# A change to a kernel

A Trainium2 kernel in raw Bass for eight cores. Each change is traced through the code before it is run; then its result is given, and at the end why.

## The inputs

From the reference program:

~~~python
kernel_name = 'mk_seq_postln_d1_jaxref_1024_9d717e'
def setup_inputs(seed: int = 0):
    np.random.seed(seed)
    _w = jnp.asarray
    def _L0_attn_setup():
        import jax, jax.numpy as jnp
        import numpy as np
        import math
        NUM_RFS = 1024
        DIM = 1024
        OUT_DIM = 1024
        B, S = (4, 2048)
        def _rfs(xw, ab, AB, gs):
            dot_products = jnp.einsum('...d,rd->...r', xw, ab[:, None] * gs)
            correction = (0.5 * jnp.sum(xw * xw, axis=-1))[..., None] * (ab * ab)
            return 1.0 / math.sqrt(NUM_RFS) * AB * jnp.exp(dot_products - correction)
        key = jax.random.key(seed)
        k1, k2, k3, k4 = jax.random.split(key, 4)
        x = jax.random.normal(k1, (B, S, DIM), dtype=jnp.float32) * 0.03
        input_weights = jax.random.normal(k2, (OUT_DIM, DIM), dtype=jnp.float32) * 0.03
        xis = jax.random.uniform(k3, (NUM_RFS,), dtype=jnp.float32) * 0.5
        proj_matrix = jax.random.normal(k4, (NUM_RFS, DIM), dtype=jnp.float32)
        return {'x': x, 'input_weights': input_weights, 'xis': xis, 'proj_matrix': proj_matrix}
    _L0_attn_in = _L0_attn_setup()
    def _L0_ffn_setup():
        import jax, jax.numpy as jnp
        import numpy as np
        DIM = 1024
        HIDDEN = 3072
        SCALE = 1.0 / 127.0
        def _dequant(w_int, dtype):
            return w_int.astype(dtype) * jnp.asarray(SCALE, dtype)
        key = jax.random.key(seed)
        k_x, k_g, k_u, k_d = jax.random.split(key, 4)
        x = jax.random.normal(k_x, (4, 2048, DIM), dtype=jnp.float32)
        w_gate = jax.random.randint(k_g, (HIDDEN, DIM), -127, 128, dtype=jnp.int32)
        w_up = jax.random.randint(k_u, (HIDDEN, DIM), -127, 128, dtype=jnp.int32)
        w_down = jax.random.randint(k_d, (DIM, HIDDEN), -127, 128, dtype=jnp.int32)
        return {'x': x, 'w_gate': w_gate, 'w_up': w_up, 'w_down': w_down}
    _L0_ffn_in = _L0_ffn_setup()
    _d = {
        "L0_attn_x": _L0_attn_in["x"],
        "L0_attn_input_weights": _L0_attn_in["input_weights"],
        "L0_attn_xis": _L0_attn_in["xis"],
        "L0_attn_proj_matrix": _L0_attn_in["proj_matrix"],
        "L0_ffn_w_gate": _L0_ffn_in["w_gate"],
        "L0_ffn_w_up": _L0_ffn_in["w_up"],
        "L0_ffn_w_down": _L0_ffn_in["w_down"],
    }
    _x0 = _d["L0_attn_x"]
    _d["L0_attn_x"] = jax.random.normal(jax.random.fold_in(jax.random.key(seed), 1), (2, 8192, 1024), dtype=_x0.dtype)
    del _x0
    return _d
~~~

## The kernel

This version passes the check below. Parts that the changes do not touch are left out, as marked.

~~~python
import math
import numpy as np
import ml_dtypes
import concourse.bass as bass
import concourse.mybir as mybir
from concourse.bass_utils import run_bass_kernel_spmd
F32 = mybir.dt.float32
BF16 = mybir.dt.bfloat16
I8 = mybir.dt.int8
AF = mybir.ActivationFunctionType
OP = mybir.AluOpType
NCORES = 8
D = 1024
H = 3072
T = 2048
TILE = 512
NT = T // TILE
NM = T // 128
DK = D // 128
RC = D // 128
HC = H // 128
HP = HC // 2
LN32 = math.log(32.0)
KB = 1024
SLOT = 7 * 1024
SBUF0 = 16512
A_BLOCK = {1: 4, 2: 5, 3: 0, 4: 1, 5: 6, 6: 3, 7: 2}
B_BLOCK = {1: 4, 2: 0, 3: 2, 4: 3, 5: 1, 6: 6, 7: 5}
SUM_OF = {6: (0, 2, OP.add), 4: (0, 1, OP.add), 5: (3, 1, OP.add),
          3: (3, 0, OP.subtract), 2: (2, 1, OP.subtract)}
SUMS = (6, 4, 5, 3, 2)
BEHIND = {3: 5, 2: 6}
def places(keys):
    return {k: n + 1 for n, k in enumerate(keys)}
FEAT_PARTS = [
    (0, (0, 1, 2, 3), (0, 1, 2, 3)), (0, (4, 5), (4, 5)),
    (1, (0, 1, 2, 3), (6, 7, 0, 1)), (1, (4, 5), (2, 3)),
    (0, (6, 7), (4, 5)), (1, (6, 7), (6, 7)),
    (2, (0, 1, 2, 3), (0, 1, 2, 3)), (2, (4, 5, 6, 7), (4, 5, 6, 7)),
    (3, (0, 1, 2, 3), (0, 1, 2, 3)),
]
FEAT_END = (3, (4, 5, 6, 7), (4, 5, 6, 7))
FEAT = places([(t, rc) for t, rcs, _ in FEAT_PARTS for rc in rcs] + [("w", rc) for rc in range(RC)]
              + [(FEAT_END[0], rc) for rc in FEAT_END[1]])
IDLE = {0: 8, 2: 2, 4: 4, 6: 9}
ON_ACT = range(7, NM - 1)
X_TODO = {8: (0, 5, 3), 9: (0, 4, 6), 10: (0, 2), 11: (1, 5, 3), 12: (1, 4, 6), 13: (1, 2)}
X_DVE = places([(0, X_TODO[i][0], o) for i in X_TODO for o in X_TODO[i][1:]] + [(1, 1, o) for o in (5, 3, 4)])
X_POOL = places([(1, 0, o) for o in (5, 3, 4, 6, 2)] + [(1, 1, o) for o in (6, 2)])
ORDER = list(range(1, HP)) + [0]
UNITS = [(0, 0), (1, 0), (0, 1), (1, 1)] + [(n, pr) for n in range(2, HP) for pr in range(2)]
END = len(UNITS) - 1
GATE_PE = places((4, 5, 1, 6, 2, 3, 7))
GATE_DVE = {0: places(("e1", "e2", "w1", "w2", "w3", "e3")),
            1: {k: 6 + v for k, v in places(("e1", "e2", "w1", "h21", "w2", "w3", "h12", "e3")).items()}}
GATE_ACT = {0: places(("c4", "g21", "g12", "g22", "g11")), 1: {"c4": 6}}
STAGES = 12
SEQ = (4, 5, 1, 3, 7, 2, 6)
S_SUMS = places([(0, 6), (0, 4), (0, 2), (0, 5), (0, 3), (1, 6), (1, 4), (1, 2), (1, 5), (1, 3)])
ADDS = places([(pr, k, m, z) for pr in range(2) for k in SEQ for m in range(4)
               for z in {4: (21,), 5: (12, 11), 1: (11,), 3: (12,), 7: (11,), 2: (21,), 6: (22,)}[k]])
POOLS = places([(pr, k, m, j) for pr in range(2) for k in SEQ for m in range(4)
                for j in range({5: 1, 1: 3, 3: 1, 2: 1}.get(k, 0))])
SQUARES = places([(pr, k, m) for pr in range(2) for k in (3, 7, 2, 6) for m in range(4)])
NORMS = places([(pr, row, m) for pr in range(2) for row in range(2) for m in range(4)])
def build_nc():
    nc = bass.Bass("TRN2", target_bir_lowering=False)
    xfm_h = nc.dram_tensor("xfm", [128, NT * 4096], F32, kind="ExternalInput")
    xtok_h = nc.dram_tensor("xtok", [T, D], F32, kind="ExternalInput")
    projT_h = nc.dram_tensor("projT", [128, 8192], F32, kind="ExternalInput")
    iwT_h = nc.dram_tensor("iwT", [128, 8192], F32, kind="ExternalInput")
    wgu_h = nc.dram_tensor("wgu", [128, HC * 2048], I8, kind="ExternalInput")
    wd_h = nc.dram_tensor("wd", [128, HC * 1024], I8, kind="ExternalInput")
    t_hbm = nc.dram_tensor("t_hbm", [128, 7, 6144], BF16, kind="Internal")
    x1_hbm = nc.dram_tensor("x1_hbm", [T, D], BF16, kind="Internal")
    xisc_h = nc.dram_tensor("xisc", [128, DK], F32, kind="ExternalInput")
    out_h = nc.dram_tensor("out", [T, D], F32, kind="ExternalOutput")
    def at(name, kb, cols, dt):
        return nc.alloc_sbuf_tensor_at(name, [128, cols], dt, offset=SBUF0 + int(kb * KB))
    mhalf = at("mhalf", 0.5, 128, BF16)
    xisc = at("xisc_sb", 1, DK, F32)
    biasx = at("biasx", 1.0625, DK, F32)
    lnst = at("lnst", 1.125, 8 * 8, F32)
    lnst2 = at("lnst2", 1.375, 8 * 16, F32)
    spare = at("spare", 1.875, DK, F32)
    proj = at("proj", 2, 8192, BF16)
    iw = at("iw", 18, 8192, BF16)
    xf = at("xf", 34, NT * 4096, BF16)
    wt = at("wt", 66, 8192, BF16)
    raw = at("raw", 82, 2 * 1024, F32)
    fe = at("fe", 82, NT * 4096, BF16)
# ... lines 92 to 108 left out
    zd = at("zd", 2, 8 * 1024, F32)
    tbuf = [at(f"tbuf{i}", kb, 6144, BF16) for i, kb in enumerate((154, 34, 178))]
    sbuf = [at(f"sbuf{i}", kb, 6144, BF16) for i, kb in enumerate((46, 166))]
    xres = at("xres", 190, 8 * 1024, BF16)
    junk2 = at("junk2", 206, 512, BF16)
    P = nc.alloc_psum_tensor("P", [128, 8 * 512], F32)
    sem = nc.alloc_semaphore
    raw_in = [sem(f"raw_in{i}") for i in range(2)]
    xis_in = sem("xis_in")
    xf_in = {(t, k): sem(f"xf_in{t}{k}") for t in range(NT) for k in range(4) if (t, k) != (0, 0)}
    pj_in = {(g, k): sem(f"pj_in{g}{k}") for g in range(2) for k in range(4) if (g, k) != (0, 0)}
    iw_in = [sem(f"iw_in{k}") for k in range(4)]
    stage_in = [sem(f"stage_in{b}") for b in range(2)]
    stage_out = [sem(f"stage_out{s}") for s in range(5)]
    ring_in = [sem(f"ring_in{s}") for s in range(2)]
    xt_in = [sem(f"xt_in{s}") for s in range(4)]
    x1_out = [sem(f"x1_out{s}") for s in range(4)]
    x1_turn = [sem(f"x1_turn{s}") for s in range(4)]
    t_in = [sem(f"t_in{b}") for b in range(3)]
    xr_in = {(row, m): sem(f"xr_in{row}{m}") for row in range(2) for m in range(4)}
    z_out = {(row, m): sem(f"z_out{row}{m}") for row in range(2) for m in range(4)}
    end_out = [sem(f"end_out{c}") for c in range(2)]
    mm_feat, mm_sx, mm_sw, mm_attn, mm_gate, mm_down = [
        sem(n) for n in ("mm_feat", "mm_sx", "mm_sw", "mm_attn", "mm_gate", "mm_down")]
    v_init, v_x0, v_bias, v_sq, v_arg, v_z, v_stat, v_x1, v_xsum, v_gate, v_ssum, v_add, v_var, v_apply = [
        sem(n) for n in ("v_init", "v_x0", "v_bias", "v_sq", "v_arg", "v_z", "v_stat", "v_x1", "v_xsum",
                         "v_gate", "v_ssum", "v_add", "v_var", "v_apply")]
    a_pj0, a_sx, a_sqw, a_sw, a_exp, a_root, a_x1, a_gate, a_sqz, a_rstd = [
        sem(n) for n in ("a_pj0", "a_sx", "a_sqw", "a_sw", "a_exp", "a_root", "a_x1", "a_gate", "a_sqz", "a_rstd")]
    g_stage, g_ring, g_xsum, g_mult, g_add = [sem(n) for n in ("g_stage", "g_ring", "g_xsum", "g_mult", "g_add")]
    def bank(b, n=1):
        return P[:, b * 512:(b + n) * 512]
    def x1_done(i):
        if i in ON_ACT:
            return a_x1, 2 * (i - ON_ACT[0] + 1)
        return v_x1, (i if i < ON_ACT[0] else ON_ACT[0]) + 1
    def x1_turned(i):
        return x1_turn[i % 4], 16 * (i // 4 + 1)
    def x1_stored(i):
        return x1_out[i % 4], 16 * (i // 4 + 1)
    def x_block(pr, i):
        if i < 4:
            row, col = ((0, 0), (1, 1), (0, 1), (1, 0))[i]
            o = (2 * pr + col) * 4096 + row * 2048
            return x1t[:, o:o + 2048]
        o = (pr * 3 + i - 4) * 2048
        return xsum[:, o:o + 2048]
    def x_half(pr, h, i):
        return x_block(pr, i).rearrange("p (dk n) -> p dk n", dk=4)[:, :, h * 256:(h + 1) * 256]
    def x_half_tokens(pr, h):
        return [8 * pr + 4 * t + 2 * h + m for t in range(2) for m in range(2)]
    def x_sum(e, pr, h, o):
        i, j, op = SUM_OF[o]
        return e.tensor_tensor(x_half(pr, h, o), x_half(pr, h, i), x_half(pr, h, j), op)
    def x_summed(pr, h, o):
        return (v_xsum, X_DVE[pr, h, o]) if (pr, h, o) in X_DVE else (g_xsum, X_POOL[pr, h, o])
    def stage_buf(s):
        return s % 2 if s < 4 else 0
    def stage_loaded(s):
        return stage_in[stage_buf(s)], 16 * ((s // 2 + 1) if s < 4 else s - 1)
    def stage_stored(s):
        return (stage_out[s], 16) if s < 4 else (stage_out[4], 16 * (s - 3))
    def stage_store(e, s):
        b = stage[stage_buf(s)]
        return e.dma_start(t_hbm[:, :, s * 512:(s + 1) * 512],
                           b[:, :].rearrange("p (k n) -> p k n", k=7)).then_inc(stage_stored(s)[0], 16)
    def ring_block(s, i, lo=0, hi=1024):
        return ring[:, s * SLOT + i * 1024 + lo:s * SLOT + i * 1024 + hi]
    def ring_loaded(n):
        return ring_in[n % 2], 16 * (n // 2 + 1)
    def ring_summed(n, w, o):
        return 10 * n + 5 * w + SUMS.index(o) + 1
    def hslot(s, half, tile):
        o = s * 4096 + half * 2048 + tile * 512
        return hact[:, o:o + 512]
    def gate_pe(u, w, k):
        return 14 * u + 7 * w + GATE_PE[k]
    def gate_dve(u, w, what):
        return 14 * u + GATE_DVE[w][what]
    def gate_act(u, w, what):
        return 6 * u + GATE_ACT[w][what]
    def gate_bufs(u, w):
        par = w * 2 + u % 2
        return ebuf[:, par * 512:(par + 1) * 512], wbuf[:, par * 512:(par + 1) * 512]
    def gate_slots(u):
        n, pr = UNITS[u]
        return {(i, j): hslot(ORDER[n], i, 2 * pr + j) for i in range(2) for j in range(2)}
    def h_block(pr, i):
        row, col = ((0, 0), (1, 1), (0, 1), (1, 0))[i]
        return hact[:, :].rearrange("p (s h t n) -> p s h t n", s=HP, h=2, t=4)[:, :, col, 2 * pr + row, :]
    S_BUF = {6: 0, 4: 1, 5: 0}
    def s_view(pr, o):
        if o < 4:
            return h_block(pr, o)
        return sbuf[S_BUF[o]][:, :].rearrange("p (s n) -> p s n", s=HP)
    def zrow(pr, row, m):
        if pr == 0:
            o = m * 2048 + row * 1024
            return zd[:, o:o + 1024].rearrange("p (c n) -> p c n", c=2)
        seg = zh[:, :].rearrange("p (s g n) -> p s g n", s=HP, g=4)
        if row == 0:
            return seg[:, 4 + 2 * m:6 + 2 * m, 2, :]
        o = m * 2048 + 1024
        return zh[:, o:o + 2 * 1024 - 512].rearrange("p (c n) -> p c n", c=3)[:, 0:3:2, :]
    def zq(pr, row, col, m):
        return zrow(pr, row, m)[:, col, :]
    def xr(row, m):
        o = row * 4096 + m * 1024
        return xres[:, o:o + 1024]
    def lcol(row, m, j):
        c = 16 * (4 * row + m) + j
        return lnst2[:, c:c + 1]
    def down_pe(i, m):
        return 4 * i + m + 1
    def applied(pr, row, m):
        return NORMS[pr, row, m]
    def sync_program(e):
# ... lines 226 to 228 left out
        def load_xt(i):
            e.dma_start(xtok[:, (i % 4) * 1024:(i % 4 + 1) * 1024],
                        xtok_h[i * 128:(i + 1) * 128, :]).then_inc(xt_in[i % 4], 16)
        def x1_away(i):
            t, m = divmod(i, 4)
            o = (i % 4) * 1024
            dst = x1t[:, t * 4096:(t + 1) * 4096].rearrange("p (dk n) -> p dk n", dk=DK)[:, :, m * 128:(m + 1) * 128]
            e.wait_ge(*x1_done(i))
            e.dma_start_transpose(dst, x1k[:, o:o + 1024]).then_inc(x1_turn[i % 4], 16)
            e.dma_start(x1_hbm[i * 128:(i + 1) * 128, :], x1k[:, o:o + 1024]).then_inc(x1_out[i % 4], 16)
# ... lines 239 to 241 left out
        for i in range(NM):
# ... lines 243 to 245 left out
            if i == 1:
                e.wait_ge(mm_feat, len(FEAT))
            if 0 < i <= ON_ACT[0]:
                x1_away(i - 1)
# ... lines 250 to 255 left out
        def load_xr(pr, row, m):
            i = 8 * pr + 4 * row + m
            e.dma_start(xr(row, m), x1_hbm[i * 128:(i + 1) * 128, :]).then_inc(xr_in[row, m], 16)
        def load_t(i):
            e.dma_start(tbuf[i % 3][:, :], t_hbm[:, B_BLOCK[SEQ[i % 7]], :]).then_inc(t_in[i % 3], 16)
# ... lines 261 to 277 left out
        def store(pr, row, m):
            i = 8 * pr + 4 * row + m
            e.wait_ge(v_apply, applied(pr, row, m))
            e.dma_start(out_h[i * 128:(i + 1) * 128, :].rearrange("p (c n) -> p c n", c=2),
                        zrow(pr, row, m)).then_inc(z_out[row, m], 16)
        for i in range(14):
            pr, k = i // 7, SEQ[i % 7]
            if i + 3 < 14:
                if k in (7, 6):
                    for m in range(2):
                        store(pr, 0 if k == 7 else 1, m)
                e.wait_ge(mm_down, down_pe(i, 3))
                load_t(i + 3)
                if k in (7, 6):
# ... lines 292 to 296 left out
            if (pr, k) == (0, 3):
                for m in range(4):
                    e.wait_ge(g_add, POOLS[0, 1, m, 2])
                    load_xr(1, 1, m)
                    load_xr(1, 0, m)
        for m in range(3):
            store(1, 1, m)
        i = NM - 1
        e.wait_ge(v_apply, applied(1, 1, 3))
        e.dma_start(out_h[i * 128:(i + 1) * 128, 0:512], zq(1, 1, 0, 3)).then_inc(end_out[0], 16)
        for row in range(2):
            for m in range(4):
                e.wait_ge(z_out[row, m], 16 if (row, m) == (1, 3) else 32)
        for c in range(2):
            e.wait_ge(end_out[c], 16)
    def gpsimd_program(e):
        def load_x(t, k):
            o = t * 4096 + k * 1024
            e.dma_start(xf[:, o:o + 1024], xfm_h[:, o:o + 1024]).then_inc(xf_in[t, k], 16)
        def load_pj(g, k):
            o = g * 4096 + k * 1024
            e.dma_start(proj[:, o:o + 1024], projT_h[:, o:o + 1024]).then_inc(pj_in[g, k], 16)
# ... lines 319 to 332 left out
        def stage_load(s):
            b = stage_buf(s)
            e.dma_start(stage[b][:, 0:2048], wd_h[:, s * 2048:(s + 1) * 2048]).then_inc(stage_in[b], 16)
        def stage_sums(s):
            b = stage[stage_buf(s)]
            e.wait_ge(*stage_loaded(s))
            for o in SUMS:
                i, j, op = SUM_OF[o]
                if o in BEHIND:
                    e.wait_ge(g_stage, 5 * s + SUMS.index(BEHIND[o]) + 1)
                e.tensor_tensor(b[:, o * 512:(o + 1) * 512], b[:, i * 512:(i + 1) * 512],
                                b[:, j * 512:(j + 1) * 512], op).then_inc(g_stage, 1)
        def load_ring(n):
            s = n % 2
            e.dma_start(ring[:, s * SLOT:s * SLOT + 4096],
                        wgu_h[:, ORDER[n] * 4096:(ORDER[n] + 1) * 4096]).then_inc(ring_in[s], 16)
        def ring_sums(n, w):
            if w == 0:
                e.wait_ge(*ring_loaded(n))
            for o in SUMS:
                i, j, op = SUM_OF[o]
                if o in BEHIND:
                    e.wait_ge(g_ring, ring_summed(n, w, BEHIND[o]))
                e.tensor_tensor(*(ring_block(n % 2, x, w * 512, w * 512 + 512) for x in (o, i, j)),
                                op).then_inc(g_ring, 1)
# ... lines 358 to 383 left out
        for u, (n, pr) in enumerate(UNITS):
# ... lines 385 to 387 left out
            e.wait_ge(v_gate, gate_dve(u, 1, "w3"))
            e.tensor_tensor(h[1, 1], wb, h[1, 1], OP.mult).then_inc(g_mult, 1)
            e.wait_ge(v_gate, gate_dve(u, 1, "e3"))
            e.tensor_tensor(h[0, 0], eb, h[0, 0], OP.mult).then_inc(g_mult, 1)
            if pr == 0:
                continue
# ... lines 394 to 404 left out
        def add(pr, k, m, j, out, a, c, op):
            return e.tensor_tensor(out, a, c, op).then_inc(g_add, 1)
        for i in range(14):
            pr, k = i // 7, SEQ[i % 7]
            for m in range(4):
                z11, z12, z21, z22 = [zq(pr, r, c, m) for r in range(2) for c in range(2)]
                x0, x1 = xr(0, m), xr(1, m)
                if k == 5:
                    e.wait_ge(xr_in[0, m], 16 * (pr + 1))
                    e.wait_ge(xr_in[1, m], 16 * (pr + 1))
                    if pr:
                        e.wait_ge(mm_down, down_pe(6, 3))
                        e.wait_ge(v_ssum, S_SUMS[0, 3])
                    else:
                        e.wait_ge(mm_gate, gate_pe(END, 1, 7))
                    add(pr, k, m, 0, z22, x1[:, 512:1024], x0[:, 512:1024], OP.subtract)
                elif k == 1:
                    e.wait_ge(v_add, ADDS[pr, 1, m, 11])
                    e.wait_ge(g_add, POOLS[pr, 5, m, 0])
                    add(pr, k, m, 0, z22, z22, z11, OP.add)
                    e.wait_ge(g_add, POOLS[pr, 1, m, 0])
                    add(pr, k, m, 1, z11, z11, x0[:, 0:512], OP.add)
                    e.wait_ge(g_add, POOLS[pr, 1, m, 1])
                    add(pr, k, m, 2, z11, z11, x1[:, 0:512], OP.subtract)
                elif k == 3:
                    e.wait_ge(v_add, ADDS[pr, 3, m, 12])
                    e.wait_ge(g_add, POOLS[pr, 1, m, 2])
                    add(pr, k, m, 0, z22, z22, z12, OP.add)
                elif k == 2:
                    e.wait_ge(v_add, ADDS[pr, 2, m, 21])
                    e.wait_ge(g_add, POOLS[pr, 3, m, 0])
                    add(pr, k, m, 0, z22, z22, z21, OP.subtract)
    def vector_program(e):
# ... lines 438 to 444 left out
        def norm_x(t):
# ... lines 446 to 448 left out
            for k in range(2):
# ... lines 450 to 455 left out
                x = xf[:, t * 4096 + a:t * 4096 + b]
                e.tensor_tensor(sqx[:, o + a:o + b], x, x, OP.mult).then_inc(v_sq, 1)
                c = o + a
                e.wait_ge(v_sq, 5 * t + 2 * k + 1)
# ... lines 460 to 464 left out
        def feat_args(t, rcs, banks):
            e.wait_ge(a_sx, t + 1)
            o = (t % 2) * 512
            for rc, b in zip(rcs, banks):
                n = FEAT[t, rc]
                s = (n - 1) % 2
                e.wait_ge(mm_feat, n)
                if n > 2:
                    e.wait_ge(a_exp, n - 2)
                e.scalar_tensor_tensor(arg[:, s * 1024:s * 1024 + 512], sbc[:, o:o + 512], xisc[:, rc:rc + 1],
                                       bank(b), OP.mult, OP.add).then_inc(v_arg, 1)
        norm_x(0)
        feat_args(*FEAT_PARTS[0])
# ... lines 478 to 484 left out
        for part in FEAT_PARTS[6:]:
            feat_args(*part)
        e.wait_ge(a_sw, 1)
        for rc in range(RC):
            n = FEAT["w", rc]
            s = (n - 1) % 2
            e.wait_ge(mm_feat, n)
            e.wait_ge(a_exp, n - 2)
            e.scalar_tensor_tensor(arg[:, s * 1024:(s + 1) * 1024], swbc[:, :], xisc[:, rc:rc + 1],
                                   bank((4 + 2 * rc) % 8, 2), OP.mult, OP.add).then_inc(v_arg, 1)
        feat_args(*FEAT_END)
        def x1_apply(i):
            o = (i % 4) * 1024
            c = 8 * (i % 8)
            e.wait_ge(a_root, 3 * i + 3)
            if i == 0:
                e.wait_ge(mm_feat, len(FEAT))
            if i >= 4:
                e.wait_ge(*x1_turned(i - 4))
                e.wait_ge(*x1_stored(i - 4))
            e.tensor_scalar(x1k[:, o:o + 1024], z1[:, (i % 3) * 1024:(i % 3 + 1) * 1024], lnst[:, c + 1:c + 2],
                            lnst[:, c + 6:c + 7], OP.add, OP.mult).then_inc(v_x1, 1)
        def x_sums(pr, h, which):
            for i in x_half_tokens(pr, h):
                e.wait_ge(*x1_turned(i))
            for o in which:
                if o in BEHIND:
                    e.wait_ge(*x_summed(pr, h, BEHIND[o]))
                x_sum(e, pr, h, o).then_inc(v_xsum, 1)
        for i in range(NM):
# ... lines 515 to 520 left out
            e.scalar_tensor_tensor(z1[:, (i % 3) * 1024:(i % 3 + 1) * 1024], bank(2 * (i % 4), 2), 1.0,
                                   xtok[:, (i % 4) * 1024:(i % 4 + 1) * 1024], OP.mult, OP.add,
                                   accum_out=col(0)).then_inc(v_z, 1)
            e.wait_ge(v_z, i + 1)
            e.tensor_scalar_mul(col(1), col(0), -1.0 / D).then_inc(v_stat, 1)
            e.wait_ge(v_stat, 3 * i + 1)
            e.scalar_tensor_tensor(col(2), col(1), -1.0, col(1), OP.mult, OP.mult).then_inc(v_stat, 1)
            e.wait_ge(v_stat, 3 * i + 2)
            e.tensor_scalar_add(col(3), col(2), 1e-5).then_inc(v_stat, 1)
            if 0 < i <= ON_ACT[0]:
                x1_apply(i - 1)
            if i in X_TODO:
                x_sums(0, X_TODO[i][0], X_TODO[i][1:])
        def gate_up(u, w):
# ... lines 535 to 538 left out
            e.wait_ge(mm_gate, gate_pe(u, w, 5))
            e.wait_ge(a_gate, gate_act(u, w, "c4"))
            e.scalar_tensor_tensor(eb, bank(bC), -sc, eb, OP.mult, OP.add).then_inc(v_gate, 1)
            e.wait_ge(mm_gate, gate_pe(u, w, 1))
            e.wait_ge(v_gate, gate_dve(u, w, "e1"))
            e.scalar_tensor_tensor(eb, bank(bA), sc, eb, OP.mult, OP.add).then_inc(v_gate, 1)
            e.wait_ge(mm_gate, gate_pe(u, w, 6))
            e.wait_ge(v_gate, gate_dve(u, w, "e2"))
            if u == 0:
                e.wait_ge(*stage_stored(3))
            if u >= 2:
                if w == 0:
                    e.wait_ge(a_gate, gate_act(u - 2, 0, "g22"))
                else:
                    e.wait_ge(g_mult, 2 * (u - 2) + 1)
            e.scalar_tensor_tensor(wb, bank(bZ), sc, eb, OP.mult, OP.add).then_inc(v_gate, 1)
            if w == 1:
                e.wait_ge(a_gate, gate_act(u, 0, "g11"))
                e.wait_ge(mm_gate, gate_pe(u, w, 2))
                e.scalar_tensor_tensor(h[1, 0], bank(bB), sc, h[1, 0], OP.mult, OP.mult).then_inc(v_gate, 1)
            e.wait_ge(mm_gate, gate_pe(u, w, 3))
            e.wait_ge(v_gate, gate_dve(u, w, "w1"))
            e.scalar_tensor_tensor(wb, bank(bC), sc, wb, OP.mult, OP.add).then_inc(v_gate, 1)
            if w == 0:
                e.wait_ge(a_gate, gate_act(u, 0, "g21"))
            e.wait_ge(v_gate, gate_dve(u, w, "w2"))
            e.scalar_tensor_tensor(wb, bank(bB), -sc, wb, OP.mult, OP.add).then_inc(v_gate, 1)
            if w == 1:
                e.scalar_tensor_tensor(h[0, 1], bank(bC), sc, h[0, 1], OP.mult, OP.mult).then_inc(v_gate, 1)
            e.wait_ge(mm_gate, gate_pe(u, w, 7))
            e.scalar_tensor_tensor(eb, bank(bA), sc, eb, OP.mult, OP.add).then_inc(v_gate, 1)
        for u in range(len(UNITS)):
            gate_up(u, 0)
# ... lines 572 to 576 left out
            if u == 0:
                x_sums(1, 1, (5,))
        def s_sum(pr, o):
            i, j, op = SUM_OF[o]
            if o in BEHIND:
                e.wait_ge(v_ssum, S_SUMS[pr, BEHIND[o]])
            e.tensor_tensor(s_view(pr, o), h_block(pr, i), h_block(pr, j), op).then_inc(v_ssum, 1)
        def add(out, b, sc, other, acc=None):
            if acc is None:
                return e.scalar_tensor_tensor(out, bank(b), sc, other, OP.mult, OP.add).then_inc(v_add, 1)
            return e.scalar_tensor_tensor(out, bank(b), sc, other, OP.mult, OP.add,
                                          accum_out=acc).then_inc(v_add, 1)
        def variance(pr, row, m, early, square_early, add_late):
            n = NORMS[pr, row, m]
            col = lambda j: lcol(row, m, j)
            e.wait_ge(a_sqz, SQUARES[pr, square_early, m])
            e.tensor_scalar(col(4), col(2 + early), 1.0 / D, 1e-5, OP.mult, OP.add).then_inc(v_var, 1)
            e.wait_ge(v_add, add_late)
            e.tensor_scalar(col(5), col(0), col(1), 1.0 / D, OP.add, OP.mult).then_inc(v_var, 1)
            e.tensor_scalar(col(6), col(0), col(1), -1.0 / D, OP.add, OP.mult).then_inc(v_var, 1)
            e.wait_ge(v_var, 4 * n - 1)
            e.scalar_tensor_tensor(col(7), col(6), col(5), col(4), OP.mult, OP.add).then_inc(v_var, 1)
        def apply(pr, row, m):
            z = zrow(pr, row, m)
            e.wait_ge(a_rstd, 2 * NORMS[pr, row, m])
            if row == 0:
                e.wait_ge(g_add, POOLS[pr, 3, m, 0])
            if (pr, row, m) == (1, 1, 3):
                for c in range(2):
                    e.tensor_scalar(z[:, c, :], z[:, c, :], lcol(row, m, 6), lcol(row, m, 9),
                                    OP.add, OP.mult).then_inc(v_apply, 1)
                return
            e.tensor_scalar(z, z, lcol(row, m, 6), lcol(row, m, 9), OP.add, OP.mult).then_inc(v_apply, 1)
        e.wait_ge(g_mult, 2 * (END - 1) + 2)
        e.wait_ge(v_gate, gate_dve(END - 1, 1, "e3"))
        e.wait_ge(mm_gate, gate_pe(END, 1, 7))
        s_sum(0, 6)
        for i in range(14):
            pr, k = i // 7, SEQ[i % 7]
            for m in range(4):
                b = (4 * i + m) % 8
                z11, z12, z21, z22 = [zq(pr, r, c, m) for r in range(2) for c in range(2)]
                x0, x1 = xr(0, m), xr(1, m)
                e.wait_ge(mm_down, down_pe(i, m))
                if k == 4:
                    e.wait_ge(xr_in[1, m], 16 * (pr + 1))
                    add(z21, b, 1.0, x1[:, 0:512])
                elif k == 5:
                    e.wait_ge(xr_in[0, m], 16 * (pr + 1))
                    add(z12, b, 1.0, x0[:, 512:1024])
                    e.wait_ge(v_add, ADDS[pr, 4, m, 21])
                    add(z11, b, -1.0, z21)
                elif k == 1:
                    e.wait_ge(v_add, ADDS[pr, 5, m, 11])
                    add(z11, b, 1.0, z11)
                elif k == 3:
                    e.wait_ge(v_add, ADDS[pr, 5, m, 12])
                    add(z12, b, 1.0, z12, lcol(0, m, 1))
                elif k == 7:
                    e.wait_ge(g_add, POOLS[pr, 1, m, 2])
                    add(z11, b, 1.0, z11, lcol(0, m, 0))
                    variance(pr, 0, m, 1, 3, ADDS[pr, 7, m, 11])
                elif k == 2:
                    e.wait_ge(v_add, ADDS[pr, 4, m, 21])
                    add(z21, b, 1.0, z21, lcol(1, m, 0))
                else:
                    e.wait_ge(g_add, POOLS[pr, 2, m, 0])
                    add(z22, b, 1.0, z22, lcol(1, m, 1))
                    variance(pr, 1, m, 0, 2, ADDS[pr, 6, m, 22])
                if k in (7, 6):
                    if m > 0:
                        apply(pr, 0 if k == 7 else 1, m - 1)
                    if m == 3:
                        apply(pr, 0 if k == 7 else 1, m)
            if k == 4:
                if pr == 1:
                    e.wait_ge(mm_down, down_pe(SEQ.index(1), 3))
                s_sum(pr, 4)
            elif k == 5:
                s_sum(pr, 2)
            elif k == 1:
                e.wait_ge(mm_down, down_pe(7 * pr + SEQ.index(5), 3))
                s_sum(pr, 5)
            elif k == 3:
# ... lines 661 to 664 left out
    def scalar_program(e):
        e.wait_ge(raw_in[1], 16)
        e.activation(proj[:, 0:1024], raw[:, 1024:2048], AF.Copy).then_inc(a_pj0, 1)
        e.wait_ge(v_init, 1)
        e.activation(lnst[:, 8:16], lnst[:, 0:8], AF.Exp)
        e.wait_ge(v_bias, 1)
        def norm_x(t, b):
            c = (t % 2) * 512
            e.wait_ge(mm_sx, t + 1)
            if t >= 2:
                e.wait_ge(v_arg, FEAT[t - 2, 7])
            e.activation(sbc[:, c:c + 512], bank(b), AF.Copy).then_inc(a_sx, 1)
        def square_w(k):
            a, b = k * 2048, (k + 1) * 2048
            e.wait_ge(iw_in[k], 16)
            e.activation(sqw[:, a:b], iw[:, a:b], AF.Square).then_inc(a_sqw, 1)
        def feats(t, rcs):
            for rc in rcs:
                n = FEAT[t, rc]
                s = (n - 1) % 2
                e.wait_ge(v_arg, n)
                e.activation(fe[:, t * 4096 + rc * 512:t * 4096 + (rc + 1) * 512], arg[:, s * 1024:s * 1024 + 512],
                             AF.Exp, bias=biasx[:, rc:rc + 1], scale=xisc[:, rc:rc + 1]).then_inc(a_exp, 1)
        norm_x(0, 7)
        feats(*FEAT_PARTS[0][:2])
# ... lines 690 to 702 left out
        e.wait_ge(mm_sw, 1)
        e.activation(swbc[:, :], bank(2, 2), AF.Copy).then_inc(a_sw, 1)
        for rc in range(RC):
            n = FEAT["w", rc]
            s = (n - 1) % 2
            e.wait_ge(v_arg, n)
            e.activation(wt[:, rc * 1024:(rc + 1) * 1024], arg[:, s * 1024:(s + 1) * 1024], AF.Exp,
                         bias=biasx[:, rc:rc + 1], scale=xisc[:, rc:rc + 1]).then_inc(a_exp, 1)
        feats(*FEAT_END[:2])
        def root(i):
            c = 8 * (i % 8)
            col = lambda j: lnst[:, c + j:c + j + 1]
            e.wait_ge(v_z, i + 1)
            e.activation(junk[:, :], z1[:, (i % 3) * 1024:(i % 3 + 1) * 1024], AF.Square,
                         accum_out=col(4)).then_inc(a_root, 1)
            e.wait_ge(v_stat, 3 * i + 3)
            e.wait_ge(a_root, 3 * i + 1)
            e.activation(col(5), col(4), AF.Ln, bias=col(3), scale=1.0 / D).then_inc(a_root, 1)
            e.wait_ge(a_root, 3 * i + 2)
            e.activation(col(6), col(5), AF.Exp, scale=-0.5).then_inc(a_root, 1)
        for i in range(NM - 1):
            root(i)
            if i in ON_ACT:
                o = (i % 4) * 1024
                c = 8 * (i % 8)
                e.wait_ge(a_root, 3 * i + 3)
                e.activation(lnst[:, c + 7:c + 8], lnst[:, c + 1:c + 2], AF.Copy,
                             scale=lnst[:, c + 6:c + 7]).then_inc(a_x1, 1)
                e.wait_ge(a_x1, 2 * (i - ON_ACT[0]) + 1)
                e.wait_ge(*x1_turned(i - 4))
                e.wait_ge(*x1_stored(i - 4))
                e.activation(x1k[:, o:o + 1024], z1[:, (i % 3) * 1024:(i % 3 + 1) * 1024], AF.Identity,
                             bias=lnst[:, c + 7:c + 8], scale=lnst[:, c + 6:c + 7]).then_inc(a_x1, 1)
        for u, (n, pr) in enumerate(UNITS):
            h = gate_slots(u)
# ... lines 738 to 740 left out
            if u >= 2:
                e.wait_ge(a_gate, gate_act(u - 2, 0, "g11"))
            e.activation(eb, bank(bB), AF.Copy, scale=1.0).then_inc(a_gate, 1)
            if u == 0:
                root(NM - 1)
# ... lines 746 to 753 left out
            e.wait_ge(mm_gate, gate_pe(u, 0, 2))
            e.activation(h[1, 0], bank(bB), AF.Silu, scale=1.0 / 127.0).then_inc(a_gate, 1)
            e.wait_ge(mm_gate, gate_pe(u, 0, 3))
            e.wait_ge(v_gate, gate_dve(u, 0, "w2"))
            e.activation(h[0, 1], bank(bC), AF.Silu, scale=1.0 / 127.0).then_inc(a_gate, 1)
            e.wait_ge(v_gate, gate_dve(u, 0, "w3"))
            e.activation(h[1, 1], wb, AF.Silu, scale=1.0 / 127.0).then_inc(a_gate, 1)
            e.wait_ge(v_gate, gate_dve(u, 0, "e3"))
            e.activation(h[0, 0], eb, AF.Silu, scale=1.0 / 127.0).then_inc(a_gate, 1)
            eb, wb = gate_bufs(u, 1)
            e.wait_ge(mm_gate, gate_pe(u, 1, 4))
            if u >= 2:
                e.wait_ge(g_mult, 2 * (u - 2) + 2)
            e.activation(eb, bank(4 + bB), AF.Copy, scale=1.0 / 16129.0).then_inc(a_gate, 1)
        def square_half(pr, k, row, col, m, added):
            e.wait_ge(v_add, added)
            n = SQUARES[pr, k, m]
            if n > 1:
                e.wait_ge(a_sqz, n - 1)
            e.activation(junk2[:, :], zq(pr, row, col, m), AF.Square,
                         accum_out=lcol(row, m, 2 + col)).then_inc(a_sqz, 1)
        def rstd(pr, row, m, k, late):
            n = NORMS[pr, row, m]
            col = lambda j: lcol(row, m, j)
            e.wait_ge(v_var, 4 * n)
            e.wait_ge(a_sqz, SQUARES[pr, k, m])
            e.activation(col(8), col(2 + late), AF.Ln, bias=col(7), scale=1.0 / D).then_inc(a_rstd, 1)
            e.wait_ge(a_rstd, 2 * n - 1)
            e.activation(col(9), col(8), AF.Exp, scale=-0.5).then_inc(a_rstd, 1)
        for i in range(14):
            pr, k = i // 7, SEQ[i % 7]
            for m in range(4):
                if k == 3:
                    square_half(pr, 3, 0, 1, m, ADDS[pr, 3, m, 12])
                elif k == 7:
                    square_half(pr, 7, 0, 0, m, ADDS[pr, 7, m, 11])
                    rstd(pr, 0, m, 7, 0)
                elif k == 2:
                    square_half(pr, 2, 1, 0, m, ADDS[pr, 2, m, 21])
                elif k == 6:
                    square_half(pr, 6, 1, 1, m, ADDS[pr, 6, m, 22])
                    rstd(pr, 1, m, 6, 1)
        i = NM - 1
        e.wait_ge(v_apply, applied(1, 1, 3) + 1)
        e.dma_start(out_h[i * 128:(i + 1) * 128, 512:1024], zq(1, 1, 1, 3)).then_inc(end_out[1], 16)
    def tensor_program(e):
        free = {b: None for b in range(8)}
        def wait_free(b):
            if free[b] is not None:
                e.wait_ge(*free[b])
        def norm_x(t, b):
            o = (t % 2) * 4096
            e.wait_ge(v_sq, 5 * t + 5)
            wait_free(b)
            e.matmul(bank(b), mhalf[:, :], sqx[:, o:o + 512], start=True, stop=False)
            e.matmul(bank(b), mhalf[:, :], sqx[:, o + 512:o + 1024], start=False, stop=True).then_inc(mm_sx, 1)
            free[b] = (a_sx, t + 1)
        def pj(rc, dk):
            if rc < 4:
                o = dk * 512 + rc * 128
            else:
                o = 4096 + (rc // 2 - 2) * 2048 + dk * 256 + (rc % 2) * 128
            return proj[:, o:o + 128]
        def feat(part, x_new=False, pj_new=None, mid=None, mid_at=6):
            t, rcs, banks = part
            for dk in range(DK):
                if dk == mid_at and mid is not None:
                    mid()
                if x_new and dk % 2 == 0:
                    if (t, dk) == (0, 0):
                        e.wait_ge(v_init, 3)
# ... lines 825 to 827 left out
                    if (t, dk) == (0, 0):
                        e.wait_ge(v_x0, 1)
                        e.wait_ge(a_pj0, 1)
                    else:
                        e.wait_ge(xf_in[t, dk // 2], 16)
# ... lines 833 to 836 left out
                for rc, b in zip(rcs, banks):
# ... lines 838 to 841 left out
                    if dk == DK - 1:
                        mm.then_inc(mm_feat, 1)
            for rc, b in zip(rcs, banks):
                free[b] = (v_arg, FEAT[t, rc])
# ... lines 846 to 855 left out
        def norm_w(b):
            for h in range(2):
                wait_free(b + h)
            for dk in range(DK):
                if dk % 2 == 0:
                    e.wait_ge(a_sqw, dk // 2 + 1)
                for h in range(2):
                    mm = e.matmul(bank(b + h), mhalf[:, :], sqw[:, dk * 1024 + h * 512:dk * 1024 + (h + 1) * 512],
                                  start=(dk == 0), stop=(dk == DK - 1))
            mm.then_inc(mm_sw, 1)
            free[b] = free[b + 1] = (a_sw, 1)
        for n in range(4):
            b0 = 4 * ((n + 1) % 2)
            for dk in range(DK):
# ... lines 870 to 874 left out
                for j in range(2):
# ... lines 876 to 881 left out
                    if dk == DK - 1:
                        mm.then_inc(mm_feat, 1)
            for j in range(2):
                free[b0 + 2 * j] = free[b0 + 2 * j + 1] = (v_arg, FEAT["w", 2 * n + j])
        feat(FEAT_END)
        for i in range(NM):
            t, m = divmod(i, 4)
            b0 = 2 * (i % 4)
            for rc in range(RC):
                if i == 0:
                    e.wait_ge(a_exp, FEAT["w", rc])
                if i == 12 and rc >= 4:
                    e.wait_ge(a_exp, FEAT[3, rc])
                for oh in range(2):
                    if rc == 0:
                        wait_free(b0 + oh)
                    o = t * 4096 + rc * 512 + m * 128
                    mm = e.matmul(bank(b0 + oh), fe[:, o:o + 128],
                                  wt[:, rc * 1024 + oh * 512:rc * 1024 + (oh + 1) * 512],
                                  start=(rc == 0), stop=(rc == RC - 1))
            mm.then_inc(mm_attn, 1)
            free[b0] = free[b0 + 1] = (v_z, i + 1)
        def product(u, w, k, b, start, stop):
# ... lines 905 to 919 left out
            for dk in range(4):
                mm = e.matmul(bank(b), ring_block(n % 2, i, w * 512 + dk * 128, w * 512 + (dk + 1) * 128),
                              x_block(pr, j)[:, dk * 512:(dk + 1) * 512],
                              start=(start and dk == 0), stop=(stop and dk == 3), skip_group_check=not start)
            mm.then_inc(mm_gate, 1)
        for u in range(len(UNITS)):
            for w in range(2):
# ... lines 927 to 932 left out
                product(u, w, 1, bA, True, True)
                wait_free(bZ)
                product(u, w, 6, bZ, True, True)
                e.wait_ge(a_gate, gate_act(u, w, "c4"))
                product(u, w, 2, bB, False, True)
                e.wait_ge(v_gate, gate_dve(u, w, "e1"))
                product(u, w, 3, bC, False, True)
                e.wait_ge(v_gate, gate_dve(u, w, "e2"))
                product(u, w, 7, bA, True, True)
                free[bZ] = (v_gate, gate_dve(u, w, "w1"))
                free[bB] = (v_gate, gate_dve(u, w, "w3"))
                free[bC] = (a_gate, gate_act(u, 0, "g12")) if w == 0 else (v_gate, gate_dve(u, w, "h12"))
                free[bA] = (v_gate, gate_dve(u, w, "e3"))
        for i in range(14):
            pr, k = i // 7, SEQ[i % 7]
            o = A_BLOCK[k]
            view = s_view(pr, o)
            tb = tbuf[i % 3]
            if k == 4:
                e.wait_ge(g_mult, 2 * (END - 1 + pr) + 2)
                e.wait_ge(v_gate, gate_dve(END - 1 + pr, 1, "e3"))
            e.wait_ge(t_in[i % 3], 16 * (i // 3 + 1))
            if o > 1:
                e.wait_ge(v_ssum, S_SUMS[pr, o])
            for m in range(4):
                b = (4 * i + m) % 8
                wait_free(b)
                for s in range(HP):
                    mm = e.matmul(bank(b), view[:, s, m * 128:(m + 1) * 128], tb[:, s * 512:(s + 1) * 512],
                                  start=(s == 0), stop=(s == HP - 1))
                mm.then_inc(mm_down, 1)
                free[b] = (v_add, ADDS[pr, k, m, {4: 21, 5: 11, 1: 11, 3: 12, 7: 11, 2: 21, 6: 22}[k]])
    with nc.Block() as block:
        block.sync(sync_program)
        block.gpsimd(gpsimd_program)
        block.vector(vector_program)
        block.scalar(scalar_program)
        block.tensor(tensor_program)
    return nc
_NC_CACHE = None
def _get_nc():
    global _NC_CACHE
    if _NC_CACHE is None:
        _NC_CACHE = build_nc()
    return _NC_CACHE
def kernel(L0_attn_x, L0_attn_input_weights, L0_attn_xis, L0_attn_proj_matrix,
           L0_ffn_w_gate, L0_ffn_w_up, L0_ffn_w_down):
    x = np.asarray(L0_attn_x, dtype=np.float32)
    iw = np.asarray(L0_attn_input_weights, dtype=np.float32)
    xis = np.asarray(L0_attn_xis, dtype=np.float32)
    proj = np.asarray(L0_attn_proj_matrix, dtype=np.float32)
    wg = np.asarray(L0_ffn_w_gate, dtype=np.int32)
    wu = np.asarray(L0_ffn_w_up, dtype=np.int32)
    wd = np.asarray(L0_ffn_w_down, dtype=np.int32)
    def pack(mT, nchunk):
        f = mT.shape[1]
        return np.ascontiguousarray(
            mT.reshape(nchunk, 128, f).transpose(1, 0, 2).reshape(128, nchunk * f))
# ... lines 991 to 1017 left out
~~~

## The check

Each version is built for the chip and then run in the instruction-level simulator with its race detector on. The run must end, and the outputs must be finite and agree with the reference within bounds. A version can fail by a data race, a semaphore race, a deadlock, NaN or inf, wrong values, a read of memory that it has not written, or a refusal by the build. The simulator fills memory that was never written with NaN and refuses most reads of bytes that still belong to an earlier tile.

## Change 1, to the kernel above

~~~diff
--- before.py
+++ after.py
@@ -58,10 +58,11 @@
 SEQ = (4, 5, 1, 3, 7, 2, 6)
 S_SUMS = places([(0, 6), (0, 4), (0, 2), (0, 5), (0, 3), (1, 6), (1, 4), (1, 2), (1, 5), (1, 3)])
 ADDS = places([(pr, k, m, z) for pr in range(2) for k in SEQ for m in range(4)
-               for z in {4: (21,), 5: (12, 11), 1: (11,), 3: (12,), 7: (11,), 2: (21,), 6: (22,)}[k]])
+               for z in {4: (21,), 5: (12, 11), 1: (11,), 3: (12,), 7: (11,), 2: (21,), 6: (22,)}[k]]
+              + ["end"])
 POOLS = places([(pr, k, m, j) for pr in range(2) for k in SEQ for m in range(4)
                 for j in range({5: 1, 1: 3, 3: 1, 2: 1}.get(k, 0))])
-SQUARES = places([(pr, k, m) for pr in range(2) for k in (3, 7, 2, 6) for m in range(4)])
+SQUARES = places([(pr, k, m) for pr in range(2) for k in (3, 7, 2, 6) for m in range(4)] + ["end"])
 NORMS = places([(pr, row, m) for pr in range(2) for row in range(2) for m in range(4)])
 def build_nc():
     nc = bass.Bass("TRN2", target_bir_lowering=False)
@@ -133,8 +134,8 @@
     v_init, v_x0, v_bias, v_sq, v_arg, v_z, v_stat, v_x1, v_xsum, v_gate, v_ssum, v_add, v_var, v_apply = [
         sem(n) for n in ("v_init", "v_x0", "v_bias", "v_sq", "v_arg", "v_z", "v_stat", "v_x1", "v_xsum",
                          "v_gate", "v_ssum", "v_add", "v_var", "v_apply")]
-    a_pj0, a_sx, a_sqw, a_sw, a_exp, a_root, a_x1, a_gate, a_sqz, a_rstd = [
-        sem(n) for n in ("a_pj0", "a_sx", "a_sqw", "a_sw", "a_exp", "a_root", "a_x1", "a_gate", "a_sqz", "a_rstd")]
+    a_pj0, a_sx, a_sqw, a_sw, a_exp, a_root, a_x1, a_gate, a_sqz, a_rstd, a_end = [
+        sem(n) for n in ("a_pj0", "a_sx", "a_sqw", "a_sw", "a_exp", "a_root", "a_x1", "a_gate", "a_sqz", "a_rstd", "a_end")]
     g_stage, g_ring, g_xsum, g_mult, g_add = [sem(n) for n in ("g_stage", "g_ring", "g_xsum", "g_mult", "g_add")]
     def bank(b, n=1):
         return P[:, b * 512:(b + n) * 512]
@@ -601,12 +602,33 @@
             e.wait_ge(a_rstd, 2 * NORMS[pr, row, m])
             if row == 0:
                 e.wait_ge(g_add, POOLS[pr, 3, m, 0])
-            if (pr, row, m) == (1, 1, 3):
-                for c in range(2):
-                    e.tensor_scalar(z[:, c, :], z[:, c, :], lcol(row, m, 6), lcol(row, m, 9),
-                                    OP.add, OP.mult).then_inc(v_apply, 1)
-                return
             e.tensor_scalar(z, z, lcol(row, m, 6), lcol(row, m, 9), OP.add, OP.mult).then_inc(v_apply, 1)
+        def end(b):
+            z = zq(1, 1, 1, 3)
+            col = lambda j: lcol(1, 3, j)
+            e.wait_ge(g_add, POOLS[1, 2, 3, 0])
+            e.scalar_tensor_tensor(z[:, 0:256], bank(b)[:, 0:256], 1.0, z[:, 0:256], OP.mult, OP.add,
+                                   accum_out=col(1)).then_inc(v_add, 1)
+            n = 4 * (len(NORMS) - 1)
+            e.wait_ge(a_sqz, SQUARES[1, 2, 3])
+            e.tensor_scalar(col(4), col(2), 1.0 / D, 1e-5, OP.mult, OP.add).then_inc(v_var, 1)
+            e.wait_ge(v_add, ADDS[1, 6, 3, 22])
+            e.tensor_scalar(col(5), col(0), col(1), -1.0 / D, OP.add, OP.mult).then_inc(v_var, 1)
+            apply(1, 1, 2)
+            e.wait_ge(a_sqz, SQUARES[1, 6, 3])
+            e.wait_ge(v_var, n + 1)
+            e.tensor_scalar_add(col(13), col(4), col(3)).then_inc(v_var, 1)
+            e.wait_ge(mm_down, down_pe(13, 3) + 1)
+            e.scalar_tensor_tensor(z[:, 256:512], bank(b)[:, 256:512], 1.0, z[:, 256:512], OP.mult, OP.add,
+                                   accum_out=col(10)).then_inc(v_add, 1)
+            e.wait_ge(v_add, ADDS["end"])
+            e.wait_ge(v_var, n + 2)
+            e.scalar_tensor_tensor(col(6), col(10), -1.0 / D, col(5), OP.mult, OP.add).then_inc(v_var, 1)
+            e.wait_ge(v_var, n + 4)
+            e.scalar_tensor_tensor(col(7), col(6), col(6), col(13), OP.mult, OP.subtract).then_inc(v_var, 1)
+            e.wait_ge(a_rstd, 2 * len(NORMS))
+            z = zq(1, 1, 0, 3)
+            e.tensor_scalar(z, z, col(6), col(9), OP.add, OP.mult).then_inc(v_apply, 1)
         e.wait_ge(g_mult, 2 * (END - 1) + 2)
         e.wait_ge(v_gate, gate_dve(END - 1, 1, "e3"))
         e.wait_ge(mm_gate, gate_pe(END, 1, 7))
@@ -618,6 +640,9 @@
                 z11, z12, z21, z22 = [zq(pr, r, c, m) for r in range(2) for c in range(2)]
                 x0, x1 = xr(0, m), xr(1, m)
                 e.wait_ge(mm_down, down_pe(i, m))
+                if (i, m) == (13, 3):
+                    end(b)
+                    continue
                 if k == 4:
                     e.wait_ge(xr_in[1, m], 16 * (pr + 1))
                     add(z21, b, 1.0, x1[:, 0:512])
@@ -780,6 +805,24 @@
             e.activation(col(8), col(2 + late), AF.Ln, bias=col(7), scale=1.0 / D).then_inc(a_rstd, 1)
             e.wait_ge(a_rstd, 2 * n - 1)
             e.activation(col(9), col(8), AF.Exp, scale=-0.5).then_inc(a_rstd, 1)
+        def end():
+            z = zq(1, 1, 1, 3)
+            col = lambda j: lcol(1, 3, j)
+            for c, key in enumerate(((1, 6, 3), "end")):
+                e.wait_ge(v_add, ADDS[1, 6, 3, 22] if c == 0 else ADDS["end"])
+                e.wait_ge(a_sqz, SQUARES[key] - 1)
+                e.activation(junk2[:, 0:256], z[:, c * 256:(c + 1) * 256], AF.Square, scale=1.0 / 32,
+                             accum_out=col(3 if c == 0 else 11)).then_inc(a_sqz, 1)
+            n = len(NORMS)
+            e.wait_ge(v_var, 4 * n + 1)
+            e.wait_ge(a_sqz, SQUARES["end"])
+            e.activation(col(8), col(7), AF.Ln, bias=col(11), scale=-1.0).then_inc(a_rstd, 1)
+            e.wait_ge(a_rstd, 2 * n - 1)
+            e.activation(col(9), col(8), AF.Exp, scale=-0.5).then_inc(a_rstd, 1)
+            e.wait_ge(a_rstd, 2 * n)
+            e.activation(col(12), col(6), AF.Copy, scale=col(9)).then_inc(a_end, 1)
+            e.wait_ge(a_end, 1)
+            e.activation(z, z, AF.Identity, bias=col(12), scale=col(9)).then_inc(a_end, 1)
         for i in range(14):
             pr, k = i // 7, SEQ[i % 7]
             for m in range(4):
@@ -790,11 +833,13 @@
                     rstd(pr, 0, m, 7, 0)
                 elif k == 2:
                     square_half(pr, 2, 1, 0, m, ADDS[pr, 2, m, 21])
+                elif (i, m) == (13, 3):
+                    end()
                 elif k == 6:
                     square_half(pr, 6, 1, 1, m, ADDS[pr, 6, m, 22])
                     rstd(pr, 1, m, 6, 1)
         i = NM - 1
-        e.wait_ge(v_apply, applied(1, 1, 3) + 1)
+        e.wait_ge(a_end, 2)
         e.dma_start(out_h[i * 128:(i + 1) * 128, 512:1024], zq(1, 1, 1, 3)).then_inc(end_out[1], 16)
     def tensor_program(e):
         free = {b: None for b in range(8)}
@@ -957,10 +1002,14 @@
             for m in range(4):
                 b = (4 * i + m) % 8
                 wait_free(b)
-                for s in range(HP):
-                    mm = e.matmul(bank(b), view[:, s, m * 128:(m + 1) * 128], tb[:, s * 512:(s + 1) * 512],
-                                  start=(s == 0), stop=(s == HP - 1))
-                mm.then_inc(mm_down, 1)
+                parts = 2 if (i, m) == (13, 3) else 1
+                width = 512 // parts
+                for c in range(parts):
+                    for s in range(HP):
+                        o = s * 512 + c * width
+                        mm = e.matmul(bank(b)[:, c * width:(c + 1) * width], view[:, s, m * 128:(m + 1) * 128],
+                                      tb[:, o:o + width], start=(s == 0), stop=(s == HP - 1))
+                    mm.then_inc(mm_down, 1)
                 free[b] = (v_add, ADDS[pr, k, m, {4: 21, 5: 11, 1: 11, 3: 12, 7: 11, 2: 21, 6: 22}[k]])
     with nc.Block() as block:
         block.sync(sync_program)
~~~

### Trace

1. The hunks, in order.
 - `ADDS` and `SQUARES` each gain a last entry `"end"`.
 - A new semaphore `a_end` is made.
 - The (1, 1, 3) branch leaves `apply`. A Vector `end(b)` is added; it touches PSUM bank b, z22, z21 and columns 0 to 13 of `lnst2`, with `v_add`, `v_var`, `v_apply`.
 - The Vector loop calls `end(b)` and continues at (13, 3).
 - A Scalar `end()` is added, using `junk2`, columns 3, 8, 9, 11 and 12, `a_sqz`, `a_rstd`, `a_end`.
 - The Scalar loop calls it, and the last store waits on `a_end` 2 in place of `v_apply` 17.
 - The last down product is issued as two groups of 256 columns in one bank, each with its own `mm_down` increment.

2. Counts. Each `pr` gives ADDS 4 × 8 = 32 entries, so `ADDS[1, 6, 3, 22]` = 64 and `"end"` = 65. `end(b)` increments `v_add` twice, taking 63 to 65. SQUARES has 2 × 4 × 4 = 32 entries, so `SQUARES[1, 6, 3]` = 32 and `"end"` = 33. Scalar's two squares wait for 31 and 32, then increment to 32 and 33. These agree.

3. Does `v_var` come out? NORMS has 16 entries and n = 60. The m = 2 variance ends at 4 × 15 = 60. Then col 4 gives 61, col 5 gives 62, col 13 gives 63, col 6 gives 64 and col 7 gives 65. The Vector waits are 61 before col 13, 62 before col 6, and 64 before col 7. Scalar waits for `4 * n + 1` = 65 with its own n = 16. Every column read through another Vector instruction has a wait covering its writer; col 13 at 63 is covered by the wait for 64.

4. Deadlock? Vector waits for `a_sqz` 32, which Scalar gives after `v_add` 64, already issued by Vector at its first add. Vector's `apply(1, 1, 2)` needs `a_rstd` 30, and Scalar finishes `rstd` for m = 2 before `end()`. Vector's wait for `mm_down` 57 depends only on TensorE, whose two groups have no wait between them. Scalar's second square needs `v_add` 65, issued after that. The last apply needs `a_rstd` 32, which follows `v_var` 65. No cycle appears.

5. Arithmetic. Scale 1/32 before Square makes col 3 and col 11 sums of z²/1024. Col 4 is the z21 square over D plus 1e-5, col 13 adds col 3. Col 5 is -(col 0 + col 1)/D and col 6 takes off col 10/D, so col 6 is minus the mean. Col 7 is mean² - col 13. Ln of -col 7 + col 11 is the log of variance plus epsilon, and Exp with -0.5 gives rstd. Col 12 = col 6 × rstd is the right bias for Identity. Values hold.

6. New columns: lcol(1, 3, 13) is 16 × 7 + 13 = 125, inside the 128 columns of `lnst2`. Columns 3, 10, 11, 12 and 13 are each written before they are read: col 3 by the first square (wait 32), col 10 by the add (wait 65), col 11 by the second square (wait 33), col 12 by Copy (wait `a_end` 1).

7. The output waits. `v_apply` reaches 15 with `apply(1, 1, 2)` and 16 with the last z21 write. Sync waits for `applied(1, 1, 3)` = 16 before storing z21 of m = 3. The z22 half is written in place by Scalar, after its own two squares and both Vector adds, and its store waits for `a_end` 2. The dropped `v_apply` 17 no longer has a producer or another printed reader.

8. PSUM at the split. At i = 13, m = 3, b = (52 + 3) % 8 = 7, and `down_pe(13, 3)` = 56. TensorE runs 12 matmuls into `bank(b)[:, 0:256]`, increments `mm_down` to 56, then goes directly to 12 more matmuls into `bank(b)[:, 256:512]`, the last of which gives 57. `wait_free(b)` is called once, before both groups.

9. Does the second group's `start=True` harm the first half? The Trainium skill's PSUM page says `first_mm` clears the written bits of the whole 2 KiB bank but not the data. The first group has ended, so its 256 columns keep their sums. Values survive.

10. May Vector read the first half while TensorE fills the second? Vector does `e.wait_ge(mm_down, down_pe(i, m))`, that is 56, and then `e.scalar_tensor_tensor(z[:, 0:256], bank(b)[:, 0:256], ...)`. Its wait for 57 comes only later, `e.wait_ge(mm_down, down_pe(13, 3) + 1)`, after the first read. TensorE has nothing to wait for between the groups: no `wait_free` and no wait on `v_add` 64. So the 12 matmuls of columns 256 to 511 and the Vector read of columns 0 to 255 are unordered.

11. Are disjoint columns enough? A bank is 512 fp32 columns, so both halves lie in bank 7 on all 128 partitions, hence in the same four quadrants. The PSUM page says that a TensorE write and a VectorE read in one bank and quadrant at once raise `PSUM_COLLISION`, measured also for disjoint columns of the bank, and that guarding goes by bank and quadrant, not by address. The earlier code keeps to that: Scalar's Silu on `bank(bC)` waits for Vector's `"w2"` read, and Vector's `"w3"` on `bank(bB)` waits for `"g21"`, both read against read.

12. Might another wait order them by chance? `g_add` for (1, 2, 3, 0) precedes the read but derives from k = 2 work, well before the second group. `a_rstd` for m = 1, taken by the previous `apply`, likewise derives from earlier products. Neither holds the read until 57 nor holds TensorE back. The overlap is also the purpose of the split, and 12 matmuls of 256 columns leave a wide window. The suspicion stands.

13. Left-out lines of `sync_program`, `scalar_program` and others do not lie between these instructions in the printed loops.

14. Weighing. Counts, columns, values and waits elsewhere hold. The one fault is the unordered Vector read of bank 7 against TensorE's writes to the other half of it. It is present on every schedule as a missing order, and ends as a PSUM bank conflict under a data-race check. The residual doubt is whether the detector judges by bank rather than by bytes. The forecast is a data race.

Verdict before the run: it fails with a data race (chance of passing: 12 in 100).

### Result

The version failed with a data race.

~~~text
PsumBankConflict: PSUM bank conflict (core 0): DVE READ(P) and the earlier PE WRITE(P) both use PSUM bank 7, partitions 0-31, and nothing orders them: the earlier instruction is PE instruction #2715 and engine DVE is only synchronized with PE instructions through #2703.
Prior Instruction I-6940 :  PE Matmult out=[dt.float32@P_set+3840:[[4096, 128], [1, 256]]] in=[dt.bfloat16@tbuf1_75_set+5888:[[6144, 128], [1, 256]], dt.bfloat16@hact_66_set+46976:[[49152, 128], [1, 128]]] start_tensor_calc=False stop_tensor_calc=True tile_size=(128, 128) tile_position=(0, 0)  update:S[mm_down]++1
Current Instruction I-2617 : DVE TensorScalarPtr out=[dt.float32@zh_67_set+8192:[[24576, 128], [1, 256]], dt.float32@lnst2_47_set+113:[[128, 128], [1, 1]]] in=[dt.float32@P_set+3584:[[4096, 128], [1, 256]], 1, dt.float32@zh_67_set+8192:[[24576, 128], [1, 256]]] op0=AluOpType.mult reverse0=False op1=AluOpType.add reverse1=False apply_transpose=False is_tensor_scalar_addr=False is_scalar_tensor_tensor=True is_tensor_tensor_scan=False negate_second_output=False  update:S[v_add]++1
~~~

## Trying a fix

Steps 10 and 11 found this fault. The DVE read at P+3584 waits for PE through #2703, the first group's last matmul; the PE write at P+3840, up to #2715, belongs to the second group. Both use bank 7, so the second group needs another bank, already read out.

~~~diff
--- before.py
+++ after.py
@@ -620,5 +620,5 @@
             e.tensor_scalar_add(col(13), col(4), col(3)).then_inc(v_var, 1)
             e.wait_ge(mm_down, down_pe(13, 3) + 1)
-            e.scalar_tensor_tensor(z[:, 256:512], bank(b)[:, 256:512], 1.0, z[:, 256:512], OP.mult, OP.add,
+            e.scalar_tensor_tensor(z[:, 256:512], bank((b + 1) % 8)[:, 256:512], 1.0, z[:, 256:512], OP.mult, OP.add,
                                    accum_out=col(10)).then_inc(v_add, 1)
             e.wait_ge(v_add, ADDS["end"])
@@ -1002,11 +1002,12 @@
             for m in range(4):
                 b = (4 * i + m) % 8
-                wait_free(b)
                 parts = 2 if (i, m) == (13, 3) else 1
                 width = 512 // parts
                 for c in range(parts):
+                    bc = (b + c) % 8
+                    wait_free(bc)
                     for s in range(HP):
                         o = s * 512 + c * width
-                        mm = e.matmul(bank(b)[:, c * width:(c + 1) * width], view[:, s, m * 128:(m + 1) * 128],
+                        mm = e.matmul(bank(bc)[:, c * width:(c + 1) * width], view[:, s, m * 128:(m + 1) * 128],
                                       tb[:, o:o + width], start=(s == 0), stop=(s == HP - 1))
                     mm.then_inc(mm_down, 1)
~~~

The second group now writes bank 0 while Vector reads bank 7. Bank 0 was last filled at i = 12, m = 0; `wait_free(0)` waits for that add, `v_add` 57, which needs nothing from the later groups, so no cycle arises. Other tiles keep their bank and wait, and the `mm_down` counts stay. The remaining risk is a second fault in the new tail, in its columns or waits, that the first one hid. Chance of passing: 90 in 100.

The patched version passed the check.

The run confirms that the two accesses no longer conflict and that the bank 0 wait causes no deadlock; the patched version was not run on a chip. The patch cures the fault and keeps the overlap and the two-part product. It takes half of bank 0 and adds a TensorE wait for `v_add` 57: `wait_free(7)`, just before the first group, waits only for `v_add` 56. Waiting for `mm_down` 57 before Vector's first read would also give the order, but loses the overlap.

## Why change 1 failed

Two engines are kept apart in PSUM by bank and quadrant, so disjoint columns of one bank do not help; the rule is on the Trainium skill's PSUM page. Before the change each down product had one `mm_down` increment, after its last matmul, so Vector read only a finished bank, and `wait_free(b)` kept the next product off it.

A chip would be exposed too: the page measured such a pair as `PSUM_COLLISION` with mostly wrong read data. This kernel on a chip: not run.

The trace in hindsight. Steps 10 and 11 decided it and hold; step 12 rightly excluded `g_add` and `a_rstd` as accidental orders. Step 1's column range is too wide, since Vector's `end(b)` leaves columns 8, 11 and 12 to Scalar. The recounts hold: `v_add` 63 to 65, `a_sqz` 32 and 33, `v_var` 60 to 65, `mm_down` 56 and 57, and column 125 of 128.

Step 14's doubt, whether the detector judges by bank rather than by bytes, is settled: the reported accesses share no bytes of `P` and were still refused. The patched version leaves the count, variance and store code of steps 2 to 7 unchanged, and it passed. Nothing decisive rested on left-out lines.

To carry over. When one product is split so that another engine may read the first part early, check that the parts lie in different PSUM banks (or quadrants), since disjoint columns of one bank still conflict. If the second part takes another bank, check that its group is ordered after that bank's last reader, by its own wait or by an earlier one.
